# A change to a kernel

A Trainium2 kernel in Tile for eight cores. Each change is traced through the code before it is run; then its result is given, and at the end why.

## The inputs

The reference program's inputs, by name, type and shape, before any split over the cores:

~~~text
x: bfloat16 [2708, 256]
adj: bfloat16 [2708, 2708]
L0_gnn_gat_W: bfloat16 [3, 256, 256]
L0_gnn_gat_a: bfloat16 [3, 512, 1]
L0_gnn_edge_Wih: bfloat16 [768, 256]
L0_gnn_edge_Whh: bfloat16 [768, 256]
L0_gnn_edge_bih: bfloat16 [768]
L0_gnn_edge_bhh: bfloat16 [768]
L0_gnn_node_Wih: bfloat16 [768, 256]
L0_gnn_node_Whh: bfloat16 [768, 256]
L0_gnn_node_bih: bfloat16 [768]
L0_gnn_node_bhh: bfloat16 [768]
L1_gnn_W: bfloat16 [256, 256]
L1_gnn_a_src: bfloat16 [4, 64]
L1_gnn_a_dst: bfloat16 [4, 64]
L1_gnn_bias: bfloat16 [256]
~~~

## The kernel

This version passes the check below. Parts that the changes do not touch are left out, as marked.

~~~python
import numpy as np
import ml_dtypes
import concourse.bass as bass
from concourse import mybir
F32 = mybir.dt.float32
BF = mybir.dt.bfloat16
ALU = mybir.AluOpType
AF = mybir.ActivationFunctionType
AX = mybir.AxisListType
ET = mybir.EngineType
N, H = 2708, 256
R, S, SP, P = 8, 339, 352, 115
TO = (0, 112, 224)
TW = (112, 112, 115)
GROUPS = [list(range(8))]
START = [338 * r + r // 2 for r in range(R)]
TINY = 1e-37
CSH = 40.0
DELTA = 1e-30
BIG = 1e38
PC = 264
def input_shard_spec():
    return {}
def kdim(r, t):
    return 114 if (r % 2 == 0 and t == 2) else TW[t]
def ov(ap):
    (rs, _), inner = ap.ap[0], ap.ap[1]
    return bass.AP(ap.tensor, ap.offset, [[rs, P], [112 * rs, 3], list(inner)])
def kernel(tc, ins, outs):
# ... lines 30 to 32 left out
    x, adj, out = ins["x"], ins["adj"], outs[0]
# ... lines 34 to 43 left out
    def manual(*more):
        return tc.manual_schedule(engines={ET.PE, ET.DVE, ET.Activation} | set(more))
    ms = manual()
    with tc.sbuf_pool(name="sb", bufs=1) as sb:
        ident = sb.tile([128, 128], BF, name="ident")
        nc.sync.dma_start(out=ident[:], in_=eye_d[:, :])
        h_own = sb.tile([P, 3, H], BF, name="h_own")
        nc.sync.dma_start(out=h_own[:], in_=ov(x[bass.ds(start, S), :]))
        own = sb.tile([128, 8], F32, name="own")
        nc.gpsimd.dma_start(out=own[:], in_=own_d[bass.ds(pid, 1), :, :].rearrange("a p r -> (a p) r"))
        ga = sb.tile([128, 3, H], BF, name="ga")
        nc.gpsimd.dma_start(out=ga[:], in_=ins["L0_gnn_gat_a"].rearrange("k o u -> k (o u)")[:, 0:256].partition_broadcast(128))
        A = sb.tile([P, 3, R, S], BF, name="A", tag="A")
        hA = sb.tile([P, R, 3, H], BF, name="hA", tag="hA")
        gW = sb.tile([128, 3, 2, H], BF, name="gW")
        def load_A(r):
            nc.sync.dma_start(out=A[:, :, r, :], in_=ov(adj[bass.ds(start, S), START[r]:START[r] + S]))
        def load_h(r):
            nc.sync.dma_start(out=hA[:, r, :, :], in_=ov(x[START[r]:START[r] + S, :]))
# ... lines 63 to 70 left out
        Aown = sb.tile([P, 3, P], BF, name="Aown")
        for t in range(3):
            nc.gpsimd.dma_start(out=Aown[:, t, :], in_=adj[bass.ds(start + TO[t], P), bass.ds(start + TO[t], P)])
        Wn = {nm: sb.tile([128, 6, H], BF, name="n_" + nm, tag="n_" + nm) for nm in ("edge_Whh", "edge_Wih", "node_Whh", "node_Wih")}
        bcol = sb.tile([128, 4, 6], BF, name="bcol")
        for i, nm in enumerate(("edge_bih", "edge_bhh", "node_bih", "node_bhh")):
            nc.gpsimd.dma_start(out=bcol[:, i, :], in_=ins["L0_gnn_" + nm].rearrange("(b p) -> p b", p=128))
        W1 = sb.tile([128, 2, 256], BF, name="W1")
        nc.gpsimd.dma_start(out=W1[:], in_=ins["L1_gnn_W"].rearrange("(b p) o -> p b o", p=128))
        a1 = sb.tile([128, 2, 256], BF, name="a1")
        nc.gpsimd.dma_start(out=a1[:, 0, :], in_=ins["L1_gnn_a_src"].rearrange("h c -> (h c)").partition_broadcast(128))
        nc.gpsimd.dma_start(out=a1[:, 1, :], in_=ins["L1_gnn_a_dst"].rearrange("h c -> (h c)").partition_broadcast(128))
        sel = sb.tile([P + 1, 128], BF, name="sel")
        nc.gpsimd.dma_start(out=sel[:], in_=sel_d[:, :])
        b1 = sb.tile([128, 256], BF, name="b1")
        nc.gpsimd.dma_start(out=b1[:], in_=ins["L1_gnn_bias"][:].partition_broadcast(128))
        ones = sb.tile([128, 128], BF, name="ones")
        AT = sb.tile([P, R, 3, SP], BF, name="AT", tag="AT")
        PT = sb.tile([P, R, 3, SP], BF, name="PT", tag="PT")
        nc.gpsimd.memset(ones[:], 1.0)
        with tc.psum_pool(name="ps", bufs=2) as ps, ms:
            hT = sb.tile([128, 2, S + 1], BF, name="hT")
            Dm = sb.tile([P, R, P], BF, name="Dm")
            csh = sb.tile([128, 1], F32, name="csh")
            wz = sb.tile([128, 512], BF, name="wz")
            nc.vector.memset(wz[:], 1.0)
            def warm(n, tag="misc", bufs=1, cols=512):
                w_ps = ps.tile([128, 512], F32, tag=tag, bufs=bufs, name="w_ps")
                for _ in range(n):
                    nc.tensor.matmul(w_ps[:, 0:cols], wz[:, 0:128], wz[:, 0:cols], start=True, stop=True)
            warm(8)
            tp = ps.tile([128, 2, 512], BF, tag="tp")
# ... lines 103 to 112 left out
            def at_pe(r):
                tpa = ps.tile([P, 3, 340], BF, tag="tp", name="tpa")
                for tj in range(3):
                    for t in range(3):
                        nc.tensor.transpose(tpa[:, tj, TO[t]:TO[t] + TW[t]], A[0:TW[t], t, r, TO[tj]:TO[tj] + P], ident[0:TW[t], 0:TW[t]])
                if r in (3, 6):
                    nc.vector.tensor_copy(out=AT[:, r, :, 0:S], in_=tpa[:, :, 0:S])
                else:
                    nc.scalar.copy(out=AT[:, r, :, 0:S], in_=tpa[:, :, 0:S])
            def at_diag(r):
                v = AT[:, r, :, :]
                blk = bass.AP(v.tensor, v.offset, [list(v.ap[0]), [SP + 112, 3], [1, P]])
                nc.vector.tensor_tensor(out=blk, in0=blk, in1=Dm[:, r, :].unsqueeze(1).to_broadcast([P, 3, P]), op=ALU.mult)
            def at_mask(r):
                nc.vector.tensor_scalar(out=PT[:, r, :, 0:340], in0=AT[:, r, :, 0:340], scalar1=0.0, scalar2=None, op0=ALU.is_gt)
            ns_ps = [ps.tile([128, S], F32, tag="acc", name="ns_ps") for _ in range(2)]
            def ns_mm(r):
                for fb in range(2):
                    for tj in range(3):
                        K = kdim(r, tj)
                        nc.tensor.matmul(ns_ps[fb][:], hA[0:K, r, tj, fb * 128:(fb + 1) * 128], AT[0:K, r, tj, 0:S],
                                         start=(r == 0 and tj == 0), stop=(r == R - 1 and tj == 2))
            wa = sb.tile([128, 2, 3], F32, name="wa")
            wap = sb.tile([128, 256], F32, name="wap")
            wab = sb.tile([128, 2, 6], BF, name="wab")
            U = sb.tile([P, R, 18], BF, name="U")
            usend = sb.tile([P, 3, 6], BF, name="usend")
            ulo = sb.tile([P, 3, 3], F32, name="ulo")
            uf = sb.tile([P, 3, 3], F32, name="uf")
            dd = sb.tile([P, 3, P], BF, name="dd")
            deH = sb.tile([128, S + 1], BF, name="deH")
# ... lines 144 to 160 left out
            u_ps = ps.tile([P, 3, 6], F32, tag="misc", bufs=1)
# ... lines 162 to 173 left out
            with tc.collective(replica_groups=GROUPS, shared_outs=[U[:]], sems=1) as cc:
                (recv,) = cc.sems
                inc = cc.remote_dma_broadcast_einops(U[:], usend[:].rearrange("p t c -> p (t c)"), remote_sem=recv, repeat="R p f -> S p R f")
                cc.wait_inc(recv, inc, acquire=[U[:]])
            for nm, w in Wn.items():
                nc.vector.memset(w[:, 0, 0:2], 0.0)
                nc.sync.dma_start(out=w[:], in_=ins["L0_gnn_" + nm].rearrange("(b p) f -> p b f", p=128))
            for r in range(4, R):
# ... lines 182 to 186 left out
                if r == 5:
                    deB_ps = ps.tile([128, S], F32, tag="misc", bufs=1)
# ... lines 189 to 192 left out
            ns_mm(R - 1)
            e_ps = ps.tile([128, 3, 6], F32, tag="misc", bufs=1)
            first = True
            for r in range(R):
                for tj in range(3):
                    K = kdim(r, tj)
# ... lines 199 to 202 left out
            elo = sb.tile([P, 3, 3], F32, name="elo")
            nc.vector.tensor_copy(out=elo[:], in_=e_ps[0:P, :, 3:6])
            ef = sb.tile([P, 3, 3], F32, name="ef")
            nc.vector.tensor_tensor(out=ef[:], in0=e_ps[0:P, :, 0:3], in1=elo[:], op=ALU.add)
            esend = sb.tile([P, 9], F32, name="esend")
            nc.vector.scalar_tensor_tensor(out=esend[:].rearrange("p (t c) -> p t c", t=3), in0=ef[:], scalar=0.2, in1=ef[:], op0=ALU.mult, op1=ALU.max)
            E = sb.tile([P, R, 9], F32, name="E")
            with tc.collective(replica_groups=GROUPS, shared_outs=[E[:]], sems=1) as cc:
                (recv,) = cc.sems
                inc = cc.remote_dma_broadcast_einops(E[:], esend[:], remote_sem=recv, repeat="R p f -> S p R f")
                cc.wait_inc(recv, inc, acquire=[E[:]])
            nsT = sb.tile([128, 2, S + 1], BF, name="nsT")
            nc.scalar.copy(out=nsT[:, 0, 0:S], in_=ns_ps[0][:])
            nc.vector.tensor_copy(out=nsT[:, 1, 0:S], in_=ns_ps[1][:])
            bh = sb.tile([128, 2, 4], F32, name="bh")
            bnh = sb.tile([128, 2, 2], F32, name="bnh")
            bni = sb.tile([128, 2, 2], F32, name="bni")
# ... lines 220 to 224 left out
            gg = sb.tile([128, 2, S + 1], BF, name="gg")
            nc.vector.tensor_tensor(out=gg[:, :, 0:S], in0=hT[:, :, 0:S], in1=deH[:, 0:S].unsqueeze(1).to_broadcast([128, 2, S]), op=ALU.mult)
            hg = sb.tile([128, 2, S + 1], BF, name="hg")
            nc.vector.scalar_tensor_tensor(out=hg[:, :, 0:S], in0=gg[:, :, 0:S], scalar=2.0, in1=hT[:, :, 0:S], op0=ALU.mult, op1=ALU.add)
            WT = {}
            def mk_wt(nm, eng):
                wt = sb.tile([128, 2, 768], BF, name="t_" + nm, tag="t_" + nm)
                for fb in range(2):
                    tpw = ps.tile([128, 768], BF, tag="gr", bufs=3, name="tpw")
                    for ob in range(6):
                        nc.tensor.transpose(tpw[:, ob * 128:(ob + 1) * 128], Wn[nm][:, ob, fb * 128:(fb + 1) * 128], ident[:])
                    if eng[fb]:
                        nc.vector.tensor_copy(out=wt[:, fb, :], in_=tpw[:])
                    else:
                        nc.scalar.copy(out=wt[:, fb, :], in_=tpw[:])
                WT[nm] = wt
            def hn_half(g):
                nm = ("edge_Whh", "node_Whh")[g]
                hnh = sb.tile([128, 2, S + 1], BF, name="hnh%d" % g)
                for fb in range(2):
                    a = ps.tile([128, S], F32, tag="tp", name="a")
                    for kb in range(2):
                        nc.tensor.matmul(a[:], WT[nm][:, kb, 512 + fb * 128:512 + (fb + 1) * 128], hT[:, kb, 0:S], start=(kb == 0), stop=(kb == 1))
                    nc.scalar.activation(out=hnh[:, fb, 0:S], in_=a[:], func=AF.Identity, scale=0.5, bias=bnh[:, g, fb:fb + 1])
                return hnh
            class Gru:
                def __init__(self, g, hnh, base2, out, pre_tags, inn_tag):
                    self.g, self.hnh, self.base2, self.out = g, hnh, base2, out
                    self.Wi, self.Wh = WT[("edge_Wih", "node_Wih")[g]], WT[("edge_Whh", "node_Whh")[g]]
                    self.th = sb.tile([128, 4, S + 1], BF, tag="th", name="th")
                    self.pt, self.it = pre_tags, inn_tag
                    self.blk, self.inn_ps, self.n, self.al, self.be = {}, {}, {}, {}, {}
                def pre(self, ob):
                    tag, nb = self.pt[ob]
                    a = ps.tile([128, S], F32, tag=tag, bufs=nb, name="a")
                    for kb in range(2):
                        nc.tensor.matmul(a[:], self.Wh[:, kb, ob * 128:(ob + 1) * 128], hT[:, kb, 0:S], start=(kb == 0), stop=False)
                    self.blk[ob] = a
                def fin(self, ob, xT):
                    a = self.blk[ob]
                    for kb in range(2):
                        nc.tensor.matmul(a[:], self.Wi[:, kb, ob * 128:(ob + 1) * 128], xT[kb], start=False, stop=(kb == 1))
                    nc.scalar.activation(out=self.th[:, ob, 0:S], in_=a[:], func=AF.Tanh, scale=0.5, bias=bh[:, self.g, ob:ob + 1])
                def inn(self, fb, xT):
                    a = ps.tile([128, S], F32, tag=self.it, name="inn")
                    nc.tensor.matmul(a[:], ident[:], self.hnh[:, fb, 0:S], start=True, stop=False)
                    for kb in range(2):
                        nc.tensor.matmul(a[:], self.Wi[:, kb, 512 + fb * 128:512 + (fb + 1) * 128], xT[kb], start=False, stop=False)
                    self.inn_ps[fb] = a
                def tt(self, fb):
                    q = sb.tile([128, S + 1], BF, tag="q", bufs=2, name="q")
                    nc.vector.tensor_tensor(out=q[:, 0:S], in0=self.th[:, fb, 0:S], in1=self.hnh[:, fb, 0:S], op=ALU.mult)
                    self.n[fb] = q
                def tn(self, fb):
                    nc.tensor.matmul(self.inn_ps[fb][:], ident[:], self.n[fb][:, 0:S], start=False, stop=True)
                    n = sb.tile([128, S + 1], BF, tag="n", bufs=2, name="n")
                    nc.scalar.activation(out=n[:, 0:S], in_=self.inn_ps[fb][:], func=AF.Tanh, bias=bni[:, self.g, fb:fb + 1])
                    self.n[fb] = n
                def zparts(self, fb):
                    z = self.th[:, 2 + fb, 0:S]
                    b_ = sb.tile([128, S + 1], BF, tag="be", bufs=2, name="be")
                    nc.vector.tensor_tensor(out=b_[:, 0:S], in0=z, in1=deH[:, 0:S], op=ALU.mult)
                    a_ = sb.tile([128, S + 1], BF, tag="al", bufs=2, name="al")
                    nc.vector.tensor_tensor(out=a_[:, 0:S], in0=z, in1=gg[:, fb, 0:S], op=ALU.mult)
                    nc.vector.tensor_tensor(out=b_[:, 0:S], in0=deH[:, 0:S], in1=b_[:, 0:S], op=ALU.subtract)
                    self.al[fb], self.be[fb] = a_, b_
                def nparts(self, fb):
                    m = sb.tile([128, S + 1], BF, tag="m", bufs=2, name="m")
                    nc.vector.tensor_tensor(out=m[:, 0:S], in0=self.n[fb][:, 0:S], in1=self.be[fb][:, 0:S], op=ALU.mult)
                    self.n[fb] = m
                def zz(self, fb):
                    z = self.th[:, 2 + fb, 0:S]
                    b_ = sb.tile([128, S + 1], BF, tag="be", bufs=2, name="be")
                    nc.vector.tensor_tensor(out=b_[:, 0:S], in0=z, in1=deH[:, 0:S], op=ALU.mult)
                    a_ = sb.tile([128, S + 1], BF, tag="al", bufs=2, name="al")
                    nc.vector.tensor_tensor(out=a_[:, 0:S], in0=z, in1=gg[:, fb, 0:S], op=ALU.mult)
                    nc.vector.tensor_tensor(out=b_[:, 0:S], in0=deH[:, 0:S], in1=b_[:, 0:S], op=ALU.subtract)
                    nc.vector.tensor_tensor(out=a_[:, 0:S], in0=a_[:, 0:S], in1=self.base2[:, fb, 0:S], op=ALU.add)
                    self.al[fb], self.be[fb] = a_, b_
                def yy(self, fb):
                    m = sb.tile([128, S + 1], BF, tag="m", bufs=2, name="m")
                    nc.vector.tensor_tensor(out=m[:, 0:S], in0=self.n[fb][:, 0:S], in1=self.be[fb][:, 0:S], op=ALU.mult)
                    nc.vector.tensor_tensor(out=self.out[:, fb, 0:S], in0=m[:, 0:S], in1=self.al[fb][:, 0:S], op=ALU.add)
            mk_wt("edge_Whh", (0, 1))
            mk_wt("edge_Wih", (0, 1))
            mk_wt("node_Whh", (0, 1))
            mk_wt("node_Wih", (0, 1))
            pf = sb.tile([P, R, 9], F32, name="pf")
            nc.scalar.activation(out=pf[:], in_=E[:], func=AF.Exp, bias=csh[0:P, :])
            pb = sb.tile([P, R, 9], BF, name="pb")
            nc.vector.tensor_copy(out=pb[:], in_=pf[:])
            Ac = sb.tile([P, R, 3, SP], BF, name="Ac", tag="A")
            nc.vector.memset(Ac[:, :, :, 0:2], 0.0)
            for r in range(R):
                nc.sync.dma_start(out=Ac[:, r, :, 0:S], in_=ov(adj[START[r]:START[r] + S, bass.ds(start, S)]))
            hps_ = {}
            def mk_hp(k, r0, r1, eng=nc.vector):
                if k not in hps_:
                    hps_[k] = sb.tile([P, R, 3, 256], BF, tag=("hpA", "hpB", "hpA")[k], name="hp%d" % k)
                for r in range(r0, r1):
                    for tj in range(3):
                        eng.tensor_scalar(out=hps_[k][:, r, tj, :], in0=hA[:, r, tj, :], scalar1=pf[:, r, tj * 3 + k:tj * 3 + k + 1], scalar2=None, op0=ALU.mult)
            dg = sb.tile([P, 3, 3, P], BF, name="dg", tag="OUTX")
            rB = sb.tile([128, 3, S + 1], F32, name="rB")
            def mk_dg(k):
                nc.vector.tensor_tensor(out=dg[:, k, :, :], in0=ident[0:P, 0:P].unsqueeze(1).to_broadcast([P, 3, P]),
                                        in1=rden[:, :, k:k + 1].to_broadcast([P, 3, P]), op=ALU.mult)
            def mk_rB(k):
                a = ps.tile([128, S], F32, tag="gr", bufs=3, name="a")
                for t in range(3):
                    nc.tensor.matmul(a[:, TO[t]:TO[t] + TW[t]], ones[0:TW[t], :], dg[0:TW[t], k, t, 0:TW[t]], start=True, stop=True, skip_group_check=True)
                nc.scalar.copy(out=rB[:, k, 0:S], in_=a[:])
            ZT = {}
            def z_mm(k, fb, r0=0, r1=R):
                if r0 == 0:
                    ZT[k, fb] = ps.tile([128, S], F32, tag="acc", name="z_ps")
                for r in range(r0, r1):
                    for tj in range(3):
                        K = kdim(r, tj)
                        nc.tensor.matmul(ZT[k, fb][:], hps_[k][0:K, r, tj, fb * 128:(fb + 1) * 128], AT[0:K, r, tj, 0:S],
                                         start=(r == 0 and tj == 0), stop=(r == R - 1 and tj == 2))
            def z_ev(k, fb):
                z = sb.tile([128, S + 1], BF, tag="ZT", bufs=4, name="ZT")
                nc.vector.tensor_tensor(out=z[:, 0:S], in0=ZT[k, fb][:], in1=rB[:, k, 0:S], op=ALU.mult)
                ZT[k, fb] = z
            es_ps = []
            def es_mm(k, fb):
                if not es_ps:
                    es_ps.extend(ps.tile([128, S], F32, tag="gr", bufs=3, name="es_ps") for _ in range(2))
                for ob in range(2):
                    nc.tensor.matmul(es_ps[ob][:], gW[:, k, fb, ob * 128:(ob + 1) * 128], ZT[k, fb][:, 0:S],
                                     start=(k == 0 and fb == 0), stop=(k == 2 and fb == 1))
            mk_hp(0, 0, 2)
            mk_hp(0, 6, R, nc.gpsimd)
            hnh0 = hn_half(0)
            hnh1 = hn_half(1)
            den_ps = ps.tile([128, 3, 3], F32, tag="misc", bufs=1)
            first = True
            for r in range(R):
                for tj in range(3):
                    K = kdim(r, tj)
# ... lines 366 to 369 left out
            rden = sb.tile([P, 3, 3], F32, name="rden")
            mk_hp(0, 2, 3)
            base2 = sb.tile([128, 2, S + 1], BF, name="base2")
            nx = [nsT[:, 0, 0:S], nsT[:, 1, 0:S]]
            g0 = Gru(0, hnh0, hg, base2, [("gr", 3)] * 4, "tp")
            for ob in range(3):
                g0.pre(ob)
            g0.fin(0, nx)
            g0.fin(1, nx)
            g0.inn(0, nx)
            g0.pre(3)
            g0.inn(1, nx)
            nc.vector.tensor_scalar(out=rden[:], in0=den_ps[0:P, :, :], scalar1=3.0, scalar2=TINY, op0=ALU.mult, op1=ALU.max)
            g0.tt(0)
            nc.vector.reciprocal(out=rden[:], in_=rden[:])
            g0.tt(1)
            z_mm(0, 0, 0, 3)
            g0.fin(2, nx)
            g0.fin(3, nx)
            mk_hp(0, 3, 5)
            g0.tn(0)
            g0.tn(1)
            z_mm(0, 0, 3, 5)
            mk_hp(0, 5, 6)
            mk_dg(0)
            z_mm(0, 0, 5, R)
            g0.zz(0)
            g0.yy(0)
            mk_dg(1)
            mk_dg(2)
            g0.zz(1)
            g0.yy(1)
            mk_rB(0)
            mk_rB(1)
            mk_rB(2)
            cm_ps = ps.tile([128, 256], F32, tag="misc", bufs=1, name="cm_ps")
            avg = sb.tile([128, 128], BF, name="avg")
            nc.gpsimd.memset(avg[:], 1.0 / 256)
            for fb in range(2):
                nc.tensor.matmul(cm_ps[:], avg[:], W1[:, fb, :], start=(fb == 0), stop=(fb == 1))
            z_ev(0, 0)
            mk_hp(1, 0, 5)
            z_mm(0, 1)
            mk_hp(1, 5, R)
            z_ev(0, 1)
            z_mm(1, 0)
            es_mm(0, 0)
            es_mm(0, 1)
            mk_hp(2, 0, 4)
            z_ev(1, 0)
            mk_hp(2, 4, R)
            z_mm(1, 1)
            Wc = sb.tile([128, 2, 268], BF, name="Wc")
            for fb in range(2):
                nc.vector.tensor_tensor(out=Wc[:, fb, 0:256], in0=W1[:, fb, :], in1=cm_ps[:], op=ALU.subtract)
            ws = sb.tile([128, 2, 8], F32, name="ws")
            for fb in range(2):
                for sd in range(2):
                    for hd in range(4):
                        nc.vector.scalar_tensor_tensor(
                            out=wap[:, 0:64], in0=Wc[:, fb, hd * 64:(hd + 1) * 64], scalar=1.0, in1=a1[:, sd, hd * 64:(hd + 1) * 64],
                            op0=ALU.mult, op1=ALU.mult, accum_out=ws[:, fb, sd * 4 + hd:sd * 4 + hd + 1])
            wcs = Wc[:, :, 256:264].rearrange("p b (h u) -> p b h u", u=2)
            nc.vector.tensor_copy(out=wcs[:, :, :, 0:1], in_=ws[:, :, 0:4].unsqueeze(3))
            nc.vector.tensor_scalar(out=wcs[:, :, :, 1:2], in0=ws[:, :, 0:4].unsqueeze(3), scalar1=-0.8, scalar2=None, op0=ALU.mult)
            nc.vector.tensor_scalar(out=Wc[:, :, 264:268], in0=ws[:, :, 4:8], scalar1=0.8, scalar2=None, op0=ALU.mult)
            z_ev(1, 1)
# ... lines 437 to 439 left out
            nm_ = sb.tile([P + 1, R, 3, SP], BF, name="nm_", tag="hpB")
            nc.vector.memset(Ac[:, :, :, S:SP], 0.0)
            def masks(r0, r1):
                for r in range(r0, r1):
                    eng = nc.gpsimd if r in (2, 3, 5, 6, 7) else nc.vector
                    eng.tensor_scalar(out=nm_[0:P, r, :, 0:340], in0=Ac[:, r, :, 0:340], scalar1=0.5, scalar2=-BIG, op0=ALU.is_le, op1=ALU.mult)
                    nc.vector.tensor_scalar(out=Ac[:, r, :, 0:340], in0=Ac[:, r, :, 0:340], scalar1=0.5, scalar2=None, op0=ALU.is_gt)
            masks(0, 2)
# ... lines 448 to 450 left out
            masks(2, 6)
            z_ev(2, 1)
            masks(6, R)
# ... lines 454 to 457 left out
            esT = sb.tile([128, 2, S + 1], BF, name="esT")
# ... lines 459 to 472 left out
            def y_part(src, fb, first=False, last=False):
                if first:
                    hps.extend(ps.tile([P, 268], F32, tag="gr", bufs=3, name="hps") for _ in range(3))
                    ya = ps.tile([P, 2, 256], F32, tag="tp", name="ya")
                    yb = ps.tile([P, 256], F32, tag="tp", name="yb")
                    yns.extend([ya[:, 0, :], ya[:, 1, :], yb[:]])
                for t in range(3):
                    w = src[:, TO[t]:TO[t] + P]
                    nc.tensor.matmul(yns[t][:, fb * 128:(fb + 1) * 128], w, ident[:], start=(first and t != 1), stop=last, skip_group_check=True)
                    nc.tensor.matmul(hps[t][:], w, Wc[:, fb, :], start=first, stop=last)
# ... lines 483 to 492 left out
            mhalf = sb.tile([P, 1], F32, name="mhalf")
            nc.gpsimd.memset(mhalf[:], -0.5)
            def ln_stats(srcs):
                sts = [sb.tile([P, 6], F32, tag="st", bufs=3, name="st") for _ in srcs]
                mvs = [sb.tile([P, 2], F32, tag="mv", bufs=3, name="mv") for _ in srcs]
                rss = [sb.tile([P, 1], F32, tag="rs", bufs=3, name="rs") for _ in srcs]
                ves = [sb.tile([P, 1], F32, tag="ve", bufs=3, name="ve") for _ in srcs]
                def stage(i, k):
                    if k == 0:
                        nc.vector.bn_stats(out=sts[i][:], in_=srcs[i])
                    elif k == 1:
                        nc.vector.bn_aggr(out=mvs[i][:], in_=sts[i][:])
                    else:
                        nc.vector.tensor_scalar(out=ves[i][:], in0=mvs[i][:, 1:2], scalar1=1e-5, scalar2=None, op0=ALU.add)
                        nc.gpsimd.tensor_tensor(out=rss[i][:], in0=ves[i][:], in1=mhalf[:], op=ALU.pow)
# ... lines 508 to 512 left out
            csend = sb.tile([128, 2, 2], F32, name="csend")
            pay = [sb.tile([P, 4, 66], BF, name="pay%d" % t) for t in range(3)]
            HP = [sb.tile([P, R, PC], BF, name="HP%d" % t, tag=("n_edge_Wih", "n_edge_Whh", "n_node_Wih")[t]) for t in range(3)]
            CS = sb.tile([128, R, 4], F32, name="CS")
            b4b = sb.tile([P, 3, 4], BF, name="b4b")
            b4 = sb.tile([P, 3, 4], F32, name="b4")
            x1b = sb.tile([P, 3, 256], BF, name="x1b")
            nmr = sb.tile([P, 3], F32, name="nmr")
            dgb = sb.tile([P, 3, 4, P], BF, name="dgb", tag="hpA")
            Bt_ps = [ps.tile([128, S], F32, tag=("acc", "acc", "misc", "gr")[hd], bufs=(2, 2, 1, 3)[hd], name="Bt_ps") for hd in range(4)]
            with tc.collective(replica_groups=GROUPS, shared_outs=[h_[:] for h_ in HP] + [CS[:]], sems=4) as cc:
                incs = []
                for t in range(3):
# ... lines 526 to 528 left out
                    ff = sb.tile([P, 4], F32, tag="ff", bufs=3, name="ff")
# ... lines 530 to 532 left out
                    nc.vector.scalar_tensor_tensor(out=nmr[:, t:t + 1], in0=mv[:, 0:1], scalar=-1.0, in1=rs[:], op0=ALU.mult, op1=ALU.mult)
                    incs.append(cc.remote_dma_broadcast_einops(HP[t][:], pay[t][:].rearrange("p h c -> p (h c)"), remote_sem=cc.sems[t], repeat="R p f -> S p R f"))
                for t in range(3):
                    nc.vector.tensor_copy(out=b4[:, t, :], in_=b4b[:, t, :])
                for t in range(3):
                    nc.vector.tensor_tensor(out=dgb[:, t, 0:2, :], in0=ident[0:P, 0:P].unsqueeze(1).to_broadcast([P, 2, P]),
                                            in1=b4b[:, t, 0:2].unsqueeze(2).to_broadcast([P, 2, P]), op=ALU.mult)
                    for hd in range(2, 4):
                        nc.scalar.mul(out=dgb[:, t, hd, :], in_=ident[0:P, 0:P], mul=b4[:, t, hd:hd + 1])
# ... lines 542 to 545 left out
                Bn = sb.tile([P, 2, 340], BF, name="Bn")
                Bt = sb.tile([P, 2, 340], BF, name="Bt")
# ... lines 548 to 554 left out
                for t in range(3):
                    mv, rs = mvs[t]
                    nc.scalar.activation(out=x1b[:, t, :], in_=yns[t], func=AF.Identity, scale=rs[:], bias=nmr[:, t:t + 1])
                ind = sb.tile([P, 2], BF, name="ind")
                nc.vector.tensor_copy(out=ind[:, 1:2], in_=ident[0:P, 114:115])
                nc.vector.tensor_scalar(out=ind[:, 0:1], in0=ident[0:P, 114:115], scalar1=-1.0, scalar2=1.0, op0=ALU.mult, op1=ALU.add)
                zcol = sb.tile([P, 2], BF, name="zcol")
                nc.gpsimd.memset(zcol[:, 0:1], 1.0)
                nc.gpsimd.memset(zcol[:, 1:2], 0.0)
                cs_ps = ps.tile([128, 2, 2], F32, tag="gr", bufs=3, name="cs_ps")
                for fb in range(2):
                    for t in range(3):
                        rhs = ind[0:TW[t], :] if t == 2 else zcol[0:TW[t], :]
                        nc.tensor.matmul(cs_ps[:, fb, :], x1b[0:TW[t], t, fb * 128:(fb + 1) * 128], rhs, start=(fb == 0 and t == 0), stop=(t == 2), skip_group_check=True)
                nc.vector.tensor_copy(out=csend[:], in_=cs_ps[:])
                incs.append(cc.remote_dma_broadcast_einops(CS[:], csend[:].rearrange("p b u -> p (b u)"), remote_sem=cc.sems[3], repeat="R p f -> S p R f"))
                for t in range(3):
                    cc.wait_inc(cc.sems[t], incs[t], acquire=[HP[t][:]])
                cc.wait_inc(cc.sems[3], incs[3], acquire=[CS[:]])
            xb = sb.tile([P, 3, 256], F32, name="xb")
        NW = 4
        wd = [sb.tile([P, 2, SP], BF, name="wd%d" % i) for i in range(NW)]
        wx = [sb.tile([P, 2, SP], BF, name="wx%d" % i) for i in range(NW)]
# ... lines 578 to 580 left out
        W1z = sb.tile([128, 2, 260], BF, name="W1z")
        nc.gpsimd.memset(W1z[:], 0.0)
        for fb in range(2):
            nc.gpsimd.tensor_copy(out=W1z[:, fb, :].rearrange("p (h c) -> p h c", h=4)[:, :, 0:64], in_=W1[:, fb, :].rearrange("p (h c) -> p h c", h=4))
        drow = sb.tile([1, 128 + 260], BF, name="drow")
# ... lines 586 to 588 left out
        with tc.psum_pool(name="ps2", bufs=1, reuse_waits="tile") as ps2, manual(ET.Pool):
            o_ps = [ps2.tile([128, 392], F32, name="o%d" % t) for t in range(3)]
            ks = [(r, tj) for tj in range(3) for r in range(R)]
            Q = [sb.tile([P, R // 2, 3, 2, 340], BF, name="Q%d" % i, tag=("AT", "PT")[i]) for i in range(2)]
            NB = 2
            xq = {}
            def qv(idx):
                r, tj = ks[idx]
                return Q[r // 4][:, r % 4, tj, :, 0:S]
            def mk_q(idx, nh, eng):
                r, tj = ks[idx]
                eng.tensor_tensor(out=qv(idx)[:, 0:nh, :], in0=nm_[0:P, r, tj, 0:S].unsqueeze(1).to_broadcast([P, nh, S]), in1=Bn[:, 0:nh, 0:S], op=ALU.add)
            def build_x(idx):
                r, tj = ks[idx]
                xp = ps2.tile([128, S], F32, tag="xp", bufs=3, name="xp")
                nc.tensor.matmul(xp[:], sel[:], nm_[:, r, tj, 0:S], start=True, stop=True)
                xq[idx] = xp
            def d_max(idx):
                r, tj = ks[idx]
                hpv = HP[tj][:, r, :].rearrange("p (h c) -> p h c", h=4)
                for hd in range(2):
                    nc.vector.tensor_scalar(out=wd[idx % NW][:, hd, 0:340], in0=Bt[:, hd, :], scalar1=hpv[:, 2 + hd, 65:66], scalar2=None, op0=ALU.max)
# ... lines 611 to 619 left out
            for idx, (r, tj) in enumerate(ks):
                K = kdim(r, tj)
# ... lines 622 to 636 left out
                if idx == 12:
                    cst = sb.tile([128, 2], F32, name="cst")
                    nc.vector.tensor_reduce(out=cst[:], in_=CS[:].rearrange("p r (b u) -> p b r u", b=2)[:, :, :, 0], axis=AX.X, op=ALU.add)
                    cst2 = sb.tile([128, 2], F32, name="cst2")
                    nc.vector.tensor_reduce(out=cst2[:], in_=CS[:].rearrange("p (q o) (b u) -> p b q o u", b=2, o=2)[:, :, :, 1, 1], axis=AX.X, op=ALU.add)
                    nc.vector.tensor_tensor(out=cst[:], in0=cst[:], in1=cst2[:], op=ALU.add)
                    mrep = sb.tile([128, 2, 128], BF, name="mrep")
                    nc.vector.tensor_scalar(out=cst[:], in0=cst[:], scalar1=DELTA / N, scalar2=None, op0=ALU.mult)
                    nc.vector.tensor_copy(out=mrep[:], in_=cst[:].unsqueeze(2).to_broadcast([128, 2, 128]))
                if idx == 14:
# ... lines 647 to 657 left out
            x2 = [sb.tile([P, 256], BF, name="x2_%d" % t) for t in range(3)]
            OUT = [sb.tile([P, R, 256], BF, name="OUT%d" % t, tag=("t_edge_Wih", "t_edge_Whh", "t_node_Wih")[t]) for t in range(3)]
            y2 = sb.tile([P, 3, 256], F32, name="y2")
            os_ = sb.tile([P, 3, 4, 65], F32, name="os_")
            with tc.collective(replica_groups=GROUPS, shared_outs=[o_[:] for o_ in OUT], sems=3) as cc:
# ... lines 663 to 666 left out
                rds = [sb.tile([P, 4], F32, tag="rd", bufs=3, name="rd") for _ in range(3)]
                def fin2(t, k):
                    yv = y2[:, t, :].rearrange("p (h c) -> p h c", h=4)
                    if k == 0:
                        nc.vector.tensor_tensor(out=os_[:, t, 0:2, :], in0=os_[:, t, 0:2, :], in1=o_ps[t][0:P, 0:130].rearrange("p (h c) -> p h c", h=2), op=ALU.add)
                    elif k == 1:
                        nc.vector.reciprocal(out=rds[t][:].unsqueeze(2), in_=os_[:, t, :, 64:65])
                    elif k == 2:
                        nc.vector.tensor_tensor(out=yv, in0=os_[:, t, :, 0:64], in1=rds[t][:].unsqueeze(2).to_broadcast([P, 4, 64]), op=ALU.mult)
                    else:
                        nc.vector.tensor_tensor(out=y2[:, t, :], in0=y2[:, t, :], in1=xb[:, t, :], op=ALU.add)
# ... lines 678 to 687 left out
            for t in range(3):
                for b in range(2):
                    K = kdim(b, t)
# ... lines 691 to 695 left out
~~~

## The check

Each version is built for the chip and then run in the instruction-level simulator with its race detector on. The run must end, and the outputs must be finite and agree with the reference within bounds. A version can fail by a data race, a semaphore race, a deadlock, NaN or inf, wrong values, a read of memory that it has not written, or a refusal by the build. The simulator fills memory that was never written with NaN and refuses most reads of bytes that still belong to an earlier tile. Tile gives a tile its slot at its first write; tiles of one tag take their slots in the order in which the code first writes them, while other ready work may be reordered; a deadlock over slots is found when the kernel is built. The race detector takes semaphore waits and drains, with what follows from them, as order. Queue order serves between TensorE's matmuls and transposes, except in the row-tile case below; on another engine it does not order a compute instruction's write after an earlier compute instruction's read, whatever the distance. It also counts as data races, when nothing orders them, two engines on one PSUM bank and 32-partition quadrant, reads included; two matmuls from different row tiles of one tiling mode into one bank and quadrant; and two Pool instructions in which different Q7 cores both read or both write the same 16 partitions, the cores being counted from each operand's start partition. A wait on an engine's compute instruction covers its earlier compute instructions. Most reads of SBUF or PSUM bytes last written under another tensor's name are refused, padding included.

## Change 1, to the kernel above

~~~diff
--- before.py
+++ after.py
@@ -175,21 +175,28 @@
                 (recv,) = cc.sems
                 inc = cc.remote_dma_broadcast_einops(U[:], usend[:].rearrange("p t c -> p (t c)"), remote_sem=recv, repeat="R p f -> S p R f")
                 cc.wait_inc(recv, inc, acquire=[U[:]])
-            for nm, w in Wn.items():
-                nc.vector.memset(w[:, 0, 0:2], 0.0)
-                nc.sync.dma_start(out=w[:], in_=ins["L0_gnn_" + nm].rearrange("(b p) f -> p b f", p=128))
             for r in range(4, R):
                 at_pe(r)
                 ns_mm(r - 1)
                 at_diag(r)
                 if r == 4:
                     nc.vector.tensor_tensor(out=dd[:], in0=Aown[:], in1=ident[0:P, 0:P].unsqueeze(1).to_broadcast([P, 3, P]), op=ALU.mult)
+                if r == 4:
+                    for nm, w in Wn.items():
+                        nc.vector.memset(w[:, 0, 0:2], 0.0)
+                        nc.sync.dma_start(out=w[:], in_=ins["L0_gnn_" + nm].rearrange("(b p) f -> p b f", p=128))
                 if r == 5:
                     deB_ps = ps.tile([128, S], F32, tag="misc", bufs=1)
                     for t in range(3):
                         nc.tensor.matmul(deB_ps[:, TO[t]:TO[t] + TW[t]], ones[0:TW[t], :], dd[0:TW[t], t, 0:TW[t]], start=True, stop=True, skip_group_check=True)
                     nc.scalar.activation(out=deH[:, 0:S], in_=deB_ps[:], func=AF.Copy, scale=0.5)
                 at_mask(r)
+            Wc = sb.tile([128, 2, 268], BF, name="Wc")
+            cm_ps = ps.tile([128, 256], F32, tag="misc", bufs=1, name="cm_ps")
+            avg = sb.tile([128, 128], BF, name="avg")
+            nc.gpsimd.memset(avg[:], 1.0 / 256)
+            for fb in range(2):
+                nc.tensor.matmul(cm_ps[:], avg[:], W1[:, fb, :], start=(fb == 0), stop=(fb == 1))
             ns_mm(R - 1)
             e_ps = ps.tile([128, 3, 6], F32, tag="misc", bufs=1)
             first = True
@@ -222,10 +229,6 @@
             nc.vector.tensor_scalar(out=bnh[:], in0=bv[:, :, 1, 4:6], scalar1=0.5, scalar2=None, op0=ALU.mult)
             nc.vector.tensor_copy(out=bni[:], in_=bv[:, :, 0, 4:6])
             nc.vector.tensor_scalar(out=bh[:], in0=bh[:], scalar1=0.5, scalar2=None, op0=ALU.mult)
-            gg = sb.tile([128, 2, S + 1], BF, name="gg")
-            nc.vector.tensor_tensor(out=gg[:, :, 0:S], in0=hT[:, :, 0:S], in1=deH[:, 0:S].unsqueeze(1).to_broadcast([128, 2, S]), op=ALU.mult)
-            hg = sb.tile([128, 2, S + 1], BF, name="hg")
-            nc.vector.scalar_tensor_tensor(out=hg[:, :, 0:S], in0=gg[:, :, 0:S], scalar=2.0, in1=hT[:, :, 0:S], op0=ALU.mult, op1=ALU.add)
             WT = {}
             def mk_wt(nm, eng):
                 wt = sb.tile([128, 2, 768], BF, name="t_" + nm, tag="t_" + nm)
@@ -305,18 +308,6 @@
                     m = sb.tile([128, S + 1], BF, tag="m", bufs=2, name="m")
                     nc.vector.tensor_tensor(out=m[:, 0:S], in0=self.n[fb][:, 0:S], in1=self.be[fb][:, 0:S], op=ALU.mult)
                     nc.vector.tensor_tensor(out=self.out[:, fb, 0:S], in0=m[:, 0:S], in1=self.al[fb][:, 0:S], op=ALU.add)
-            mk_wt("edge_Whh", (0, 1))
-            mk_wt("edge_Wih", (0, 1))
-            mk_wt("node_Whh", (0, 1))
-            mk_wt("node_Wih", (0, 1))
-            pf = sb.tile([P, R, 9], F32, name="pf")
-            nc.scalar.activation(out=pf[:], in_=E[:], func=AF.Exp, bias=csh[0:P, :])
-            pb = sb.tile([P, R, 9], BF, name="pb")
-            nc.vector.tensor_copy(out=pb[:], in_=pf[:])
-            Ac = sb.tile([P, R, 3, SP], BF, name="Ac", tag="A")
-            nc.vector.memset(Ac[:, :, :, 0:2], 0.0)
-            for r in range(R):
-                nc.sync.dma_start(out=Ac[:, r, :, 0:S], in_=ov(adj[START[r]:START[r] + S, bass.ds(start, S)]))
             hps_ = {}
             def mk_hp(k, r0, r1, eng=nc.vector):
                 if k not in hps_:
@@ -354,10 +345,37 @@
                 for ob in range(2):
                     nc.tensor.matmul(es_ps[ob][:], gW[:, k, fb, ob * 128:(ob + 1) * 128], ZT[k, fb][:, 0:S],
                                      start=(k == 0 and fb == 0), stop=(k == 2 and fb == 1))
-            mk_hp(0, 0, 2)
+            mk_wt("edge_Whh", (0, 1))
+            mk_wt("edge_Wih", (0, 1))
+            gg = sb.tile([128, 2, S + 1], BF, name="gg")
+            nc.vector.tensor_tensor(out=gg[:, :, 0:S], in0=hT[:, :, 0:S], in1=deH[:, 0:S].unsqueeze(1).to_broadcast([128, 2, S]), op=ALU.mult)
+            hg = sb.tile([128, 2, S + 1], BF, name="hg")
+            nc.vector.scalar_tensor_tensor(out=hg[:, :, 0:S], in0=gg[:, :, 0:S], scalar=2.0, in1=hT[:, :, 0:S], op0=ALU.mult, op1=ALU.add)
+            hnh0 = hn_half(0)
+            base2 = sb.tile([128, 2, S + 1], BF, name="base2")
+            nx = [nsT[:, 0, 0:S], nsT[:, 1, 0:S]]
+            g0 = Gru(0, hnh0, hg, base2, [("gr", 3)] * 4, "acc")
+            for ob in range(3):
+                g0.pre(ob)
+            g0.fin(0, nx)
+            g0.fin(1, nx)
+            g0.inn(0, nx)
+            g0.inn(1, nx)
+            g0.fin(2, nx)
+            g0.pre(3)
+            g0.fin(3, nx)
+            pf = sb.tile([P, R, 9], F32, name="pf")
+            nc.scalar.activation(out=pf[:], in_=E[:], func=AF.Exp, bias=csh[0:P, :])
+            pb = sb.tile([P, R, 9], BF, name="pb")
+            nc.vector.tensor_copy(out=pb[:], in_=pf[:])
+            Ac = sb.tile([P, R, 3, SP], BF, name="Ac", tag="A")
+            nc.vector.memset(Ac[:, :, :, 0:2], 0.0)
+            for r in range(R):
+                nc.sync.dma_start(out=Ac[:, r, :, 0:S], in_=ov(adj[START[r]:START[r] + S, bass.ds(start, S)]))
+            mk_hp(0, 0, 1)
             mk_hp(0, 6, R, nc.gpsimd)
-            hnh0 = hn_half(0)
-            hnh1 = hn_half(1)
+            g0.tt(0)
+            g0.tt(1)
             den_ps = ps.tile([128, 3, 3], F32, tag="misc", bufs=1)
             first = True
             for r in range(R):
@@ -367,59 +385,24 @@
                         nc.tensor.matmul(den_ps[:, t, :], PT[0:K, r, tj, TO[t]:TO[t] + 128], pb[0:K, r, tj * 3:tj * 3 + 3],
                                          start=first, stop=(r == R - 1 and tj == 2), skip_group_check=True)
                         first = False
-            rden = sb.tile([P, 3, 3], F32, name="rden")
-            mk_hp(0, 2, 3)
-            base2 = sb.tile([128, 2, S + 1], BF, name="base2")
-            nx = [nsT[:, 0, 0:S], nsT[:, 1, 0:S]]
-            g0 = Gru(0, hnh0, hg, base2, [("gr", 3)] * 4, "tp")
-            for ob in range(3):
-                g0.pre(ob)
-            g0.fin(0, nx)
-            g0.fin(1, nx)
-            g0.inn(0, nx)
-            g0.pre(3)
-            g0.inn(1, nx)
-            nc.vector.tensor_scalar(out=rden[:], in0=den_ps[0:P, :, :], scalar1=3.0, scalar2=TINY, op0=ALU.mult, op1=ALU.max)
-            g0.tt(0)
-            nc.vector.reciprocal(out=rden[:], in_=rden[:])
-            g0.tt(1)
-            z_mm(0, 0, 0, 3)
-            g0.fin(2, nx)
-            g0.fin(3, nx)
-            mk_hp(0, 3, 5)
             g0.tn(0)
             g0.tn(1)
-            z_mm(0, 0, 3, 5)
+            mk_hp(0, 1, 2)
+            mk_wt("node_Whh", (0, 0))
+            rden = sb.tile([P, 3, 3], F32, name="rden")
+            mk_hp(0, 2, 4)
+            nc.vector.tensor_scalar(out=rden[:], in0=den_ps[0:P, :, :], scalar1=3.0, scalar2=TINY, op0=ALU.mult, op1=ALU.max)
+            mk_wt("node_Wih", (0, 0))
+            mk_hp(0, 4, 5)
+            nc.vector.reciprocal(out=rden[:], in_=rden[:])
             mk_hp(0, 5, 6)
-            mk_dg(0)
-            z_mm(0, 0, 5, R)
-            g0.zz(0)
-            g0.yy(0)
-            mk_dg(1)
-            mk_dg(2)
-            g0.zz(1)
-            g0.yy(1)
-            mk_rB(0)
-            mk_rB(1)
-            mk_rB(2)
-            cm_ps = ps.tile([128, 256], F32, tag="misc", bufs=1, name="cm_ps")
-            avg = sb.tile([128, 128], BF, name="avg")
-            nc.gpsimd.memset(avg[:], 1.0 / 256)
+            hnh1 = hn_half(1)
+            z_mm(0, 0)
+            for k in range(3):
+                mk_dg(k)
             for fb in range(2):
-                nc.tensor.matmul(cm_ps[:], avg[:], W1[:, fb, :], start=(fb == 0), stop=(fb == 1))
-            z_ev(0, 0)
-            mk_hp(1, 0, 5)
-            z_mm(0, 1)
-            mk_hp(1, 5, R)
-            z_ev(0, 1)
-            z_mm(1, 0)
-            es_mm(0, 0)
-            es_mm(0, 1)
-            mk_hp(2, 0, 4)
-            z_ev(1, 0)
-            mk_hp(2, 4, R)
-            z_mm(1, 1)
-            Wc = sb.tile([128, 2, 268], BF, name="Wc")
+                g0.zz(fb)
+                g0.yy(fb)
             for fb in range(2):
                 nc.vector.tensor_tensor(out=Wc[:, fb, 0:256], in0=W1[:, fb, :], in1=cm_ps[:], op=ALU.subtract)
             ws = sb.tile([128, 2, 8], F32, name="ws")
@@ -433,6 +416,21 @@
             nc.vector.tensor_copy(out=wcs[:, :, :, 0:1], in_=ws[:, :, 0:4].unsqueeze(3))
             nc.vector.tensor_scalar(out=wcs[:, :, :, 1:2], in0=ws[:, :, 0:4].unsqueeze(3), scalar1=-0.8, scalar2=None, op0=ALU.mult)
             nc.vector.tensor_scalar(out=Wc[:, :, 264:268], in0=ws[:, :, 4:8], scalar1=0.8, scalar2=None, op0=ALU.mult)
+            mk_rB(0)
+            mk_rB(1)
+            mk_rB(2)
+            z_ev(0, 0)
+            mk_hp(1, 0, 5)
+            z_mm(0, 1)
+            mk_hp(1, 5, R)
+            z_ev(0, 1)
+            z_mm(1, 0)
+            es_mm(0, 0)
+            es_mm(0, 1)
+            mk_hp(2, 0, 4)
+            z_ev(1, 0)
+            mk_hp(2, 4, R)
+            z_mm(1, 1)
             z_ev(1, 1)
             z_mm(2, 0)
             es_mm(1, 0)
@@ -441,16 +439,14 @@
             nc.vector.memset(Ac[:, :, :, S:SP], 0.0)
             def masks(r0, r1):
                 for r in range(r0, r1):
-                    eng = nc.gpsimd if r in (2, 3, 5, 6, 7) else nc.vector
-                    eng.tensor_scalar(out=nm_[0:P, r, :, 0:340], in0=Ac[:, r, :, 0:340], scalar1=0.5, scalar2=-BIG, op0=ALU.is_le, op1=ALU.mult)
+                    nc.vector.tensor_scalar(out=nm_[0:P, r, :, 0:340], in0=Ac[:, r, :, 0:340], scalar1=0.5, scalar2=-BIG, op0=ALU.is_le, op1=ALU.mult)
                     nc.vector.tensor_scalar(out=Ac[:, r, :, 0:340], in0=Ac[:, r, :, 0:340], scalar1=0.5, scalar2=None, op0=ALU.is_gt)
-            masks(0, 2)
+            masks(0, 5)
             z_ev(2, 0)
             z_mm(2, 1)
             es_mm(2, 0)
-            masks(2, 6)
+            masks(5, R)
             z_ev(2, 1)
-            masks(6, R)
             g1 = Gru(1, hnh1, base2, None, [("gr", 3), ("tp", 2), ("tp", 2), ("misc", 1)], "acc")
             for ob in range(4):
                 g1.pre(ob)
@@ -513,14 +509,22 @@
             csend = sb.tile([128, 2, 2], F32, name="csend")
             pay = [sb.tile([P, 4, 66], BF, name="pay%d" % t) for t in range(3)]
             HP = [sb.tile([P, R, PC], BF, name="HP%d" % t, tag=("n_edge_Wih", "n_edge_Whh", "n_node_Wih")[t]) for t in range(3)]
+            ind = sb.tile([P, 2, 2], BF, name="ind")
+            nc.gpsimd.memset(ind[:, 0, 0:1], 1.0)
+            nc.gpsimd.memset(ind[:, 0, 1:2], 0.0)
+            nc.gpsimd.tensor_copy(out=ind[:, 1, 1:2], in_=ident[0:P, 114:115])
+            nc.gpsimd.tensor_scalar(out=ind[:, 1, 0:1], in0=ident[0:P, 114:115], scalar1=-1.0, scalar2=1.0, op0=ALU.mult, op1=ALU.add)
             CS = sb.tile([128, R, 4], F32, name="CS")
+            cst = sb.tile([128, 2], F32, name="cst")
+            cst2 = sb.tile([128, 2], F32, name="cst2")
+            mrep = sb.tile([128, 2, 128], BF, name="mrep")
             b4b = sb.tile([P, 3, 4], BF, name="b4b")
             b4 = sb.tile([P, 3, 4], F32, name="b4")
             x1b = sb.tile([P, 3, 256], BF, name="x1b")
             nmr = sb.tile([P, 3], F32, name="nmr")
             dgb = sb.tile([P, 3, 4, P], BF, name="dgb", tag="hpA")
             Bt_ps = [ps.tile([128, S], F32, tag=("acc", "acc", "misc", "gr")[hd], bufs=(2, 2, 1, 3)[hd], name="Bt_ps") for hd in range(4)]
-            with tc.collective(replica_groups=GROUPS, shared_outs=[h_[:] for h_ in HP] + [CS[:]], sems=4) as cc:
+            with tc.collective(replica_groups=GROUPS, shared_outs=[h_[:] for h_ in HP], sems=3) as cc:
                 incs = []
                 for t in range(3):
                     mv, rs = mvs[t]
@@ -530,15 +534,16 @@
                     nc.vector.tensor_scalar(out=ff[:].unsqueeze(2), in0=pay[t][:, :, 64:65], scalar1=rs[:], scalar2=None, op0=ALU.mult)
                     nc.vector.tensor_tensor(out=pay[t][:, :, 0:64], in0=hps[t][:, 0:256].rearrange("p (h c) -> p h c", h=4),
                                             in1=ff[:].unsqueeze(2).to_broadcast([P, 4, 64]), op=ALU.mult)
+                    incs.append(cc.remote_dma_broadcast_einops(HP[t][:], pay[t][:].rearrange("p h c -> p (h c)"), remote_sem=cc.sems[t], repeat="R p f -> S p R f"))
+                for t in range(3):
+                    mv, rs = mvs[t]
                     nc.vector.scalar_tensor_tensor(out=nmr[:, t:t + 1], in0=mv[:, 0:1], scalar=-1.0, in1=rs[:], op0=ALU.mult, op1=ALU.mult)
-                    incs.append(cc.remote_dma_broadcast_einops(HP[t][:], pay[t][:].rearrange("p h c -> p (h c)"), remote_sem=cc.sems[t], repeat="R p f -> S p R f"))
-                for t in range(3):
-                    nc.vector.tensor_copy(out=b4[:, t, :], in_=b4b[:, t, :])
-                for t in range(3):
-                    nc.vector.tensor_tensor(out=dgb[:, t, 0:2, :], in0=ident[0:P, 0:P].unsqueeze(1).to_broadcast([P, 2, P]),
-                                            in1=b4b[:, t, 0:2].unsqueeze(2).to_broadcast([P, 2, P]), op=ALU.mult)
-                    for hd in range(2, 4):
-                        nc.scalar.mul(out=dgb[:, t, hd, :], in_=ident[0:P, 0:P], mul=b4[:, t, hd:hd + 1])
+                for t in range(3):
+                    mv, rs = mvs[t]
+                    nc.scalar.activation(out=x1b[:, t, :], in_=yns[t], func=AF.Identity, scale=rs[:], bias=nmr[:, t:t + 1])
+                for t in range(3):
+                    nc.vector.tensor_tensor(out=dgb[:, t, :, :], in0=ident[0:P, 0:P].unsqueeze(1).to_broadcast([P, 4, P]),
+                                            in1=b4b[:, t, :].unsqueeze(2).to_broadcast([P, 4, P]), op=ALU.mult)
                 for h0 in (0, 2):
                     for t in range(3):
                         for hd in range(h0, h0 + 2):
@@ -553,24 +558,7 @@
                     nc.scalar.copy(out=Bt[:, hd, 0:S], in_=Bt_ps[2 + hd][0:P, :])
                 nc.sync.dma_start(out=nm_[P:P + 1, :, :, 0:S].rearrange("p r t s -> p (r t) s"), in_=Bn[0:1, 1, 0:S].unsqueeze(1).to_broadcast([1, R * 3, S]))
                 for t in range(3):
-                    mv, rs = mvs[t]
-                    nc.scalar.activation(out=x1b[:, t, :], in_=yns[t], func=AF.Identity, scale=rs[:], bias=nmr[:, t:t + 1])
-                ind = sb.tile([P, 2], BF, name="ind")
-                nc.vector.tensor_copy(out=ind[:, 1:2], in_=ident[0:P, 114:115])
-                nc.vector.tensor_scalar(out=ind[:, 0:1], in0=ident[0:P, 114:115], scalar1=-1.0, scalar2=1.0, op0=ALU.mult, op1=ALU.add)
-                zcol = sb.tile([P, 2], BF, name="zcol")
-                nc.gpsimd.memset(zcol[:, 0:1], 1.0)
-                nc.gpsimd.memset(zcol[:, 1:2], 0.0)
-                cs_ps = ps.tile([128, 2, 2], F32, tag="gr", bufs=3, name="cs_ps")
-                for fb in range(2):
-                    for t in range(3):
-                        rhs = ind[0:TW[t], :] if t == 2 else zcol[0:TW[t], :]
-                        nc.tensor.matmul(cs_ps[:, fb, :], x1b[0:TW[t], t, fb * 128:(fb + 1) * 128], rhs, start=(fb == 0 and t == 0), stop=(t == 2), skip_group_check=True)
-                nc.vector.tensor_copy(out=csend[:], in_=cs_ps[:])
-                incs.append(cc.remote_dma_broadcast_einops(CS[:], csend[:].rearrange("p b u -> p (b u)"), remote_sem=cc.sems[3], repeat="R p f -> S p R f"))
-                for t in range(3):
                     cc.wait_inc(cc.sems[t], incs[t], acquire=[HP[t][:]])
-                cc.wait_inc(cc.sems[3], incs[3], acquire=[CS[:]])
             xb = sb.tile([P, 3, 256], F32, name="xb")
         NW = 4
         wd = [sb.tile([P, 2, SP], BF, name="wd%d" % i) for i in range(NW)]
@@ -634,16 +622,27 @@
                 for t in range(3):
                     c = slice(TO[t], TO[t] + 128)
                     nc.tensor.matmul(o_ps[t][:, 260:391], Ac[0:K, r, tj, c], HP[tj][0:K, r, 0:131], start=(idx == 0), stop=False, skip_group_check=True)
-                if idx == 12:
-                    cst = sb.tile([128, 2], F32, name="cst")
+                if idx == 3:
+                    cs_ps = ps2.tile([128, 2, 2], F32, name="cs_ps")
+                    for fb in range(2):
+                        for t in range(3):
+                            nc.tensor.matmul(cs_ps[:, fb, :], x1b[0:TW[t], t, fb * 128:(fb + 1) * 128], ind[0:TW[t], t // 2, :], start=(fb == 0 and t == 0), stop=(t == 2), skip_group_check=True)
+                if idx == 4:
+                    with tc.collective(replica_groups=GROUPS, shared_outs=[CS[:]], sems=1) as cc:
+                        nc.vector.tensor_copy(out=csend[:], in_=cs_ps[:])
+                        inc = cc.remote_dma_broadcast_einops(CS[:], csend[:].rearrange("p b u -> p (b u)"), remote_sem=cc.sems[0], repeat="R p f -> S p R f")
+                        cc.wait_inc(cc.sems[0], inc, acquire=[CS[:]])
+                if idx == 14:
                     nc.vector.tensor_reduce(out=cst[:], in_=CS[:].rearrange("p r (b u) -> p b r u", b=2)[:, :, :, 0], axis=AX.X, op=ALU.add)
-                    cst2 = sb.tile([128, 2], F32, name="cst2")
                     nc.vector.tensor_reduce(out=cst2[:], in_=CS[:].rearrange("p (q o) (b u) -> p b q o u", b=2, o=2)[:, :, :, 1, 1], axis=AX.X, op=ALU.add)
+                if idx == 15:
                     nc.vector.tensor_tensor(out=cst[:], in0=cst[:], in1=cst2[:], op=ALU.add)
-                    mrep = sb.tile([128, 2, 128], BF, name="mrep")
+                    nc.vector.tensor_copy(out=b4[:], in_=b4b[:])
+                if idx == 16:
                     nc.vector.tensor_scalar(out=cst[:], in0=cst[:], scalar1=DELTA / N, scalar2=None, op0=ALU.mult)
+                if idx == 17:
                     nc.vector.tensor_copy(out=mrep[:], in_=cst[:].unsqueeze(2).to_broadcast([128, 2, 128]))
-                if idx == 14:
+                if idx == 19:
                     for t in range(3):
                         for fb in range(2):
                             nc.tensor.matmul(o_ps[t][:, 0:260], mrep[:, fb, :], W1z[:, fb, :], start=False, stop=False, skip_group_check=True)
~~~

### Trace

1. The diff, in order.
- Hunk 1: the `Wn` memsets and loads move into `r == 4`. `Wc`, `cm_ps` (PSUM tag `misc`, bufs=1), `avg` and the two `cm_ps` matmuls move ahead of `ns_mm(R - 1)` and `e_ps`.
- Hunks 2 and 3: `gg`, `hg`, the `mk_wt` calls, `pf`, `pb` and `Ac` are removed here to be re-placed later.
- Hunk 4: GRU 0 is issued earlier, with `inn` on tag `acc` instead of `tp`; `den_ps` follows.
- Hunk 5: `node_*` transposes, `hn_half(1)`, `z_mm(0, 0)`, `mk_dg`, `zz`/`yy`, then the `Wc` subtraction that reads `cm_ps`; the old `cm_ps` block is removed.
- Hunks 6 and 7: `mk_rB`, `z_ev` and the rest follow the `Wc` work; `masks` runs on Vector only.
- Hunks 8 to 10: `ind` becomes [P, 2, 2] on Pool; `dgb` is formed by Vector alone; the `CS` broadcast leaves this collective (sems 4 to 3).
- Hunk 11: `cs_ps` moves into pool `ps2`, the `CS` collective sits at idx 4, and the reductions run at idx 14 to 17.

2. `Wn`. The new order is `nc.vector.memset(w[:, 0, 0:2], 0.0)` then the `nc.sync.dma_start` over the whole tile, inside `r == 4`. Each of the four tags is written once here, and its next tile under the tag is `HP`, much later. The first printed read is the transpose in `mk_wt("edge_Whh", ...)`, after the loop. Tile tracks the memset-to-DMA overlap and the DMA-to-transpose read, so this place holds.

3. `cm_ps`. Who writes its inputs? `W1` is loaded by a Pool-queue DMA near the top, and `avg` by `nc.gpsimd.memset(avg[:], 1.0 / 256)` immediately before the matmuls. `W1[:, fb, :]` is [128, 256] and the output is 256 fp32, 1024 bytes, inside one 2 KiB bank. The operands are legal.

4. The slots of tag `misc`, which has one buffer. In issue order its printed tiles are: the `warm` tile, `u_ps`, `deB_ps`, now `cm_ps`, `e_ps`, `den_ps`, and later the `g1` block and `Bt_ps[2]`.
- `deB_ps` is written in the trip r = 5 and read by `nc.scalar.activation(out=deH...)` in that same trip, so its slot can come free before `cm_ps`.
- `cm_ps` gets the slot at its first matmul. Its last accessors are the two Vector instructions `nc.vector.tensor_tensor(out=Wc[:, fb, 0:256], in0=W1[:, fb, :], in1=cm_ps[:], op=ALU.subtract)`.
- `e_ps = ps.tile([128, 3, 6], F32, tag="misc", bufs=1)` comes next, and its first write needs that same slot.

Question: can both subtractions have run by then? They remain in hunk 5, after `g0.yy(fb)`. No copy of `cm_ps` to SBUF was added by the diff; only `Wc = sb.tile(...)` moved up, which allocates without reading.

5. Could the Vector queue run those subtractions ahead? The region is under `ms`, and `manual` lists `ET.PE, ET.DVE, ET.Activation`, so Vector follows the order written. On that queue `nc.vector.tensor_copy(out=elo[:], in_=e_ps[0:P, :, 3:6])` stands before the subtractions. The Trainium skill states that the VectorE queue is strict FIFO. The cycle is:
- the `e_ps` matmuls wait for the release of `cm_ps`;
- that release waits for the `Wc` subtractions on Vector;
- those stand behind the `elo` copy on the same engine;
- the `elo` copy waits for the `e_ps` matmuls.

A second turn exists through `den_ps`: its first write needs the same slot, while `rden` reads `den_ps` on Vector, also before the subtractions. The exponent path closes it again: `esend`, `E`, `pf` and `pb` all depend on `e_ps`.

6. Might a left-out line free `cm_ps`? The omitted lines 199 to 202 belong to the `e_ps` loop, and the later reader is printed as an unchanged line, so `cm_ps` stays live whatever stands between. Might the bank total give another slot? `misc` 1, `tp` 2, `acc` 2, `gr` 3 add to 8 banks, all of PSUM, and `misc` is declared with bufs=1. There is no second place for `e_ps`.

7. GRU 0 on `acc`. `ns_ps[0]` and `ns_ps[1]` hold both slots until the `nsT` copies, which precede `g0.inn`. The two `inn` tiles are read by `tn(0)` and `tn(1)`, and the next `acc` tile is in `z_mm(0, 0)`, after both. For `gr`, `pre(0)` to `pre(2)` take three slots, and `fin(0)` to `fin(2)` come before `pre(3)`. That order can progress.

8. Names at construction: `Gru(0, ...)` looks up `WT["edge_Wih"]` and `WT["edge_Whh"]` only, both made. `hn_half(1)` needs `node_Whh`, made two lines earlier than its call. `mk_hp(0, ...)` covers 0, 1, 2 to 3, 4, 5 and, on Pool, 6 to 7: all eight before `z_mm(0, 0)`. `masks` covers 0 to 4 and 5 to 7.

9. The column sums. `ind[0:TW[t], t // 2, :]` selects [1, 0] for t = 0 and 1 and the 114-indicator for t = 2, matching the former `zcol`/`ind` choice. In `ps2`, `o_ps` takes 3 banks, `xp` 3 and `cs_ps` 1, seven of the printed tags. `CS` is acquired at idx 4 and reduced at idx 14; `mrep` is written at 17 and used at 19. `csend` is written inside the collective before its broadcast. These places show no failure of their own; the omitted loop lines cannot be checked.

10. Weighing. The cycle of steps 4 and 5 follows from one slot, two tiles and the written Vector order; it does not depend on timing, and slot waits of this kind are found while the kernel is built. No possible race could be reached before it. The forecast is a deadlock over the `misc` slot, between `cm_ps` and `e_ps`.

Verdict before the run: it deadlocks (chance of passing: 3 in 100).

### Result

The version deadlocked.

~~~text
concourse.bass_interp.DeadlockException: Deadlock detected!
Tile e_ps_404 (needed by I-405, InstMatmult from kernel.py::207) is waiting for a slot of tag 'misc' of pool 'ps' (bufs=1); all of that tag's slots are held by cm_ps_393.
If the tiles on a line above must be live at the same time, raise bufs= for their tag or give some of them another tag.
Core 0, ins I-406, InstMatmult from kernel.py::207 deadlocked waiting for instruction I-405, InstMatmult from kernel.py::207 to start in instruction I-406
Core 0, ins I-407, InstMatmult from kernel.py::207 deadlocked waiting for instruction I-406, InstMatmult from kernel.py::207 to start in instruction I-407
Core 0, ins I-410, InstMatmult from kernel.py::207 deadlocked waiting for instruction I-407, InstMatmult from kernels/tile_own_7
~~~

## Trying a fix

Steps 4 and 5 found this: cm_ps_393 holds the one misc slot that e_ps_404 needs at I-405; I-406 and I-407 queue behind, and the I-410 line is cut. Both Wc subtractions must precede the elo copy, so they belong directly after the cm_ps matmuls.

~~~diff
--- before.py
+++ after.py
@@ -198,4 +198,6 @@
             for fb in range(2):
                 nc.tensor.matmul(cm_ps[:], avg[:], W1[:, fb, :], start=(fb == 0), stop=(fb == 1))
+            for fb in range(2):
+                nc.vector.tensor_tensor(out=Wc[:, fb, 0:256], in0=W1[:, fb, :], in1=cm_ps[:], op=ALU.subtract)
             ns_mm(R - 1)
             e_ps = ps.tile([128, 3, 6], F32, tag="misc", bufs=1)
@@ -404,6 +406,4 @@
                 g0.zz(fb)
                 g0.yy(fb)
-            for fb in range(2):
-                nc.vector.tensor_tensor(out=Wc[:, fb, 0:256], in0=W1[:, fb, :], in1=cm_ps[:], op=ALU.subtract)
             ws = sb.tile([128, 2, 8], F32, name="ws")
             for fb in range(2):
~~~

The subtractions now need only W1 and the cm_ps matmuls, and stand before elo on Vector, so the misc slot passes from cm_ps to e_ps and then to den_ps after the elo and ef reads. No tile or bank is added, and Wc keeps its own slot until ws and the later matmuls read it. What remains is a second fault that the build stop hid, most likely in the moved CS collective or in left-out lines. Chance of passing: 83 in 100.

The patched version passed the check.

The run confirms the cause and that the order builds and passes, though not on a chip. The patch cures the fault. It gives up the late place of the subtractions: the first `e_ps` matmul now waits for both. "Both Wc subtractions must precede the elo copy" is too strong: an SBUF copy of `cm_ps` taken there would free the slot too. Leaving the `cm_ps` matmuls after the `rden` read of `den_ps`, where they stood before the change, would also break the cycle. The second fault that the try named did not appear.

## Why change 1 failed

The deciding rule is that a slot stays held until its tile's last accessor has run; that `cm_ps` held the tag's one slot comes from `bufs=1` in the code and from the message. Before the change, `cm_ps` was first written after `rden` had read `den_ps`, and its subtractions came before the next printed `misc` tile, so each tile of the tag could be released in turn.

On a chip. The build stops while the instructions are being ordered, so no program exists and nothing reaches a chip.

The trace in hindsight. Step 4, with the Vector order of step 5, decided it, and the message confirms the pair of tiles.

Step 2 is false where it says of each of the four tags that "its next tile under the tag is `HP`": `HP` uses three, `n_edge_Wih`, `n_edge_Whh` and `n_node_Wih`; none is printed for `n_node_Whh`. Step 8 is false in "made two lines earlier than its call": `mk_wt("node_Whh", (0, 0))` stands eight lines before `hnh1 = hn_half(1)`. Neither bears on the cycle.

The bank sum in step 6, 1 + 2 + 2 + 3 = 8, is right. Step 6 places left-out lines 199 to 202 in the `e_ps` loop without seeing them; the message bears this out, since its `kernel.py::207`, the `e_ps` matmul, is line 200 before the seven lines that change 1 adds on balance above it. The failing version never got as far as testing step 7, or the order and values in step 9; the patched version passed with the lines they treat unchanged.

To carry over. When a change moves a tile's writer earlier in a tag whose slots will then all be held, check that the tile's last reader can run without the next tile that needs its slot: neither the reader's inputs nor anything ahead of it on a manually ordered engine may wait for that next tile.
